# A change to a kernel

A Trainium2 kernel in raw Bass. Each change is traced through the code before it is run; then its result is given, and at the end why.

## The inputs

From the reference program:

~~~python
kernel_name = 'mk_adaln_ffn_d1_seqx_r8_fa4d2c'
_drawn_inputs = setup_inputs
def setup_inputs(seed: int=0):
    np.random.seed(seed)
    _w = jnp.asarray
    def _rec_inputs():
        import jax
        import jax.numpy as jnp
        _rk = jax.random.key(seed)
        x = -0.000125 + 0.9999 * jax.random.normal(jax.random.fold_in(_rk, 1), (128, 32, 512), jnp.float32)
        _lenS = 32 - jax.random.randint(jax.random.fold_in(_rk, 7), (128,), 0, max(1, 32 // 4) + 1, jnp.int32)
        _lenS2 = 32 - jax.random.randint(jax.random.fold_in(_rk, 8), (128,), 0, max(1, 32 // 4) + 1, jnp.int32)
        cond_128 = 0.0061147 + 1.02565 * jax.random.normal(jax.random.fold_in(_rk, 11), (128, 128), jnp.float32)
        fside_S_0 = -0.022604 + 0.987366 * jax.random.normal(jax.random.fold_in(_rk, 12), (32,), jnp.float32)
        return (x, cond_128, fside_S_0)
    x, cond_128, fside_S_0 = _rec_inputs()
    def _L0_cond_setup():
        import jax, jax.numpy as jnp
        import numpy as np
        from jax import lax
        N, C_IN, L = (32, 32, 512)
        C_OUT, K, GROUPS = (32, 9, 4)
        C_DIM, PAD, STRIDE = (128, 4, 1)
        key = jax.random.key(seed)
        k1, k2, k3, k4, k5 = jax.random.split(key, 5)
        x = jax.random.normal(k1, (N, C_IN, L), dtype=jnp.float32)
        c = jax.random.normal(k2, (N, C_DIM), dtype=jnp.float32)
        weight = jax.random.normal(k3, (C_OUT, C_IN // GROUPS, K), dtype=jnp.float32)
        c_weight = jax.random.normal(k4, (C_OUT, C_DIM), dtype=jnp.float32)
        bias = jax.random.normal(k5, (C_OUT,), dtype=jnp.float32)
        return {'x': x, 'c': c, 'weight': weight, 'c_weight': c_weight, 'bias': bias}
    _L0_cond_all = _L0_cond_setup()
    _L0_cond_in = {k: v for k, v in _L0_cond_all.items() if k in ('weight', 'c_weight')}
    del _L0_cond_all
    def _L0_ffn_setup():
        import jax, jax.numpy as jnp
        import numpy as np
        D = 512
        F = 1376
        B, S = (4, 256)
        key = jax.random.key(seed)
        k_x, k_g, k_u, k_d = jax.random.split(key, 4)
        scale = 0.02
        return {'x': jax.random.normal(k_x, (B, S, D), dtype=jnp.float32), 'W_gate': jax.random.normal(k_g, (F, D), dtype=jnp.float32) * scale, 'W_up': jax.random.normal(k_u, (F, D), dtype=jnp.float32) * scale, 'W_down': jax.random.normal(k_d, (D, F), dtype=jnp.float32) * scale}
    _L0_ffn_all = _L0_ffn_setup()
    _L0_ffn_in = {k: v for k, v in _L0_ffn_all.items() if k in ('W_gate', 'W_up', 'W_down')}
    del _L0_ffn_all
    return {'x': x, 'cond_128': cond_128, 'fside_S_0': fside_S_0, 'L0_cond_weight': _L0_cond_in['weight'], 'L0_cond_c_weight': _L0_cond_in['c_weight'], 'L0_ffn_W_gate': _L0_ffn_in['W_gate'], 'L0_ffn_W_up': _L0_ffn_in['W_up'], 'L0_ffn_W_down': _L0_ffn_in['W_down']}
def setup_inputs(seed=0):
    import zlib
    import numpy as np
    out = dict(_drawn_inputs(seed))
    spreads = {}
    factors = {}
    for name, (base, spread) in spreads.items():
        noise = np.random.default_rng([zlib.crc32(name.encode()), seed]).standard_normal(out[name].shape)
        drawn = base * np.exp(spread * noise) if base else spread * noise
        out[name] = jnp.asarray(drawn.astype(out[name].dtype))
    for name, factor in factors.items():
        out[name] = (out[name] * factor).astype(out[name].dtype)
    return out
~~~

## The kernel

This version passes the check below. Parts that the changes do not touch are left out, as marked.

~~~python
from contextlib import ExitStack
import concourse.bass as bass
from concourse import mybir
F32 = mybir.dt.float32
F32R = mybir.dt.float32r
BF16 = mybir.dt.bfloat16
ALU = mybir.AluOpType
ACT = mybir.ActivationFunctionType
P = 128
def adaln_ffn(nc, x, cond, bias, conv_w, ctx_w, w_gate, w_up, w_down, out):
    N, CH, L = x.shape
    _, CG, TAPS = conv_w.shape
    F = w_gate.shape[0]
    G = CH // CG
    PAD = TAPS // 2
    R = P // CG
    KC = L // P
    JJ = P // R
    WB = 4
    STEPS = L // R // WB
    TOK = WB * P
    OB = TOK // N
    FC = -(-F // P)
    HEAD_P = R - PAD
    HEAD0 = HEAD_P * CG
    HALO = TAPS - 1
    QN = HALO + R
    TB0 = (R - HALO) * CG
    ROW = L + PAD
    CPG = STEPS + 1
# ... lines 31 to 35 left out
    KINDS = 7
    RAW_A1, RAW_A2, K_S2, K_S1, K_S3, RAW_B2, K_S4 = range(KINDS)
# ... lines 38 to 49 left out
    NG = 3
    NNAT = 4
# ... lines 52 to 60 left out
    def down_at(g, f, half, part):
        return base(g) + PRODUCTS + 2 * f + part + (2 * FC if g == 0 and half == 1 else 0)
    TOTAL = base(G)
# ... lines 64 to 74 left out
    with ExitStack() as ctx:
        def sb(name, shape, dt=F32, stack=ctx):
            return stack.enter_context(nc.sbuf_tensor(name, shape, dt))
        def sem(name):
# ... lines 79 to 84 stand in the diff
        with ExitStack() as early:
            x_gate = sb("x_gate", [P, KC, P], F32, early)
            t_all = sb("t_all", [P, 4, 2, P], F32, early)
            up1 = sb("up1", [P, TOK], F32R, early)
            reorder = sb("reorder", [P, P], F32, early)
        g_hi = sb("g_hi", [P, NG, TOK], F32R)
        g_lo = sb("g_lo", [P, NG, TOK], F32R)
        stage = sb("stage", [P, KC, CG, P])
        mix = sb("mix", [P, 5, TOK])
        w_nat = sb("w_nat", [P, NNAT, ROW])
        xt_hi = sb("xt_hi", [P, (2 * WB + 1) * P], F32R)
        xt_lo = sb("xt_lo", [P, (2 * WB + 1) * P], F32R)
        x_in = sb("x_in", [P, CG, HALO + P + HALO])
        x_turn = sb("x_turn", [P, 2 * WB * P])
        win = sb("win", [P, JJ, P])
# ... lines 100 to 110 stand in the diff
        def paired(grp):
            return grp >= PAIRED
        def down_nat(f):
            return w_nat[:, (f + 2) % NDOWN, 0:L].rearrange("d (q f) -> d q f", q=KC)
        x_first = g_all[:, 0:KC - 1, :, :].rearrange("p i a t -> p i (a t)").rearrange("p i (c l) -> p i c l", c=CG)
        win_first = g_all[:, 3:3 + KC, :, :].rearrange("p i a t -> p i (a t)").rearrange("p i (w n) -> p i w n", w=JJ)
        s_first = {K_S1: g_all[:, 7, :, :], K_S2: g_all[:, 8, :, :], K_S3: g_all[:, 10, :, :], K_S4: g_all[:, 9, :, :]}
        blk_first = copy0.rearrange("n (b r c) -> n b r c", b=WB, r=R)
        res = g_all[:, 8:10, :, :].rearrange("p a b t -> p (a b) t")
        ctx_w_rep = res[:, 0, :].rearrange("d (g p o) -> d g p o", g=G, p=R)
        cond_nat = res[:, 1, 0:P]
        cond_t = res[:, 1, P:2 * P]
        ctx_w_nat = res[0:CH, 1, 256:384]
        conv_w_t = res[0:CG * TAPS, 1, 384:384 + 3 * CH // 2].bitcast(BF16).rearrange("k (a o) -> k a o", a=3)
        conv_w_nat = res[0:CH, 1, 432:432 + CG * TAPS]
        conv_w_rest = res[0:CG * TAPS, 2, 160:160 + 2 * CH].rearrange("k (a o) -> k a o", a=2)
        one = res[0:1, 2, 256:257]
        bias_col = res[:, 2, 448:448 + G]
# ... lines 129 to 133 left out
        banks = [ctx.enter_context(nc.psum_tensor(f"bank{n}", [P, TOK], F32)) for n in range(8)]
        chain_ps = (banks[0], banks[1])
        second_ps, third_ps = banks[2], banks[3]
        xt_ps, conv_ps, gate_ps, up_ps = banks[4:8]
        setup_a, setup_b = banks[1], banks[2]
# ... lines 139 to 144 left out
        consts = sem("consts")
        setup_t = sem("setup_t")
        ctx_w_ready = sem("ctx_w_ready")
        cond_ready = sem("cond_ready")
# ... lines 149 to 153 left out
        toep_done = sem("toep_done")
# ... lines 155 to 170 left out
        x_loaded = sem("x_loaded")
        x_blocked = sem("x_blocked")
        x_turned = sem("x_turned")
# ... lines 174 to 180 stand in the diff
        conv_out = sem("conv_out")
        staged = [sem(f"staged{i}") for i in range(KC)]
        s_done = {k: sem(f"s_done{k}") for k in (K_S1, K_S2, K_S3, K_S4)}
# ... lines 184 to 223 left out
        def slot_w(s, part, q, w):
            at = (2 * part + q) * P
            return ring[:, s % NS, at:at + w]
        def up1_w(part, q, w):
            at = (2 * part + q) * P
            return up1[:, at:at + w]
        def up1_half(part, w):
            return up1[:, 2 * part * P:2 * (part + 1) * P].rearrange("p (q f) -> p q f", q=2)[:, :, 0:w]
        def slot_half(s, part, w):
            return ring[:, s % NS, 2 * part * P:2 * (part + 1) * P].rearrange("p (q f) -> p q f", q=2)[:, :, 0:w]
# ... lines 234 to 241 left out
        def x_place(grp, i):
            return x_first[:, i - 1] if grp == 0 and i > 0 else x_in[:, :, HALO:HALO + P]
        def blocks(grp, k):
            return blk_first if grp == 0 and k % 2 == 1 else x_blk
        def copy_block(copy, grp, k):
            r0 = (k % 2) * WB * R
            copy(blocks(grp, k)[:, :, :, :], x_place(grp, k // 2)[:, :, r0:r0 + WB * R]
# ... lines 249 to 265 stand in the diff
            return ((w_hi, v_hi), (w_lo, v_hi), (w_hi, v_lo))
        def ahead(g, m):
            steps = (("split", RAW_A1), ("split", RAW_A2), ("split", RAW_B2), ("sum", K_S1), ("split", K_S1), ("sum", K_S3),
                     ("split", K_S3), ("sum", K_S2), ("split", K_S2), ("sum", K_S4), ("split", K_S4))
            n = m - (FC if g == 0 else 3)
            return steps[n] if g + 1 < G and 0 <= n < len(steps) else (None, None)
        def stage_window(queue, grp, i, w):
            queue.dma_start(stage[w * R:(w + 1) * R, i, :, :].rearrange("r o n -> r (o n)"), windows(grp, i)[:, w, :]
# ... lines 274 to 276 left out
        def _(sp):
            def load_x(grp, i):
                if grp > 0:
                    size = P + HALO if paired(grp) and i < KC - 1 else P
                    for quad in range(NB):
                        for c in range(CQ):
                            sp.dma_start(x_in[quad * QUAD:(quad + 1) * QUAD, c::CQ, HALO:HALO + size],
# ... lines 284 to 327 left out
            def stage_step(grp, k):
                sp.wait_ge(conv_out, CPG * grp + k + 2)
# ... lines 330 to 350 left out
            sp.wait_ge(conv_out, CPG - 1)
            for w in range(WB - 2):
                stage_window(sp, 0, KC - 1, w)
            sp.wait_ge(conv_out, CPG)
# ... lines 355 to 358 left out
            for g in range(G):
                if g > 0:
                    refill(product_at(g, 0, 0))
                for f in range(FC):
# ... lines 363 to 369 left out
                    if g + 1 < G and k in (1, 3, 5):
                        sp.wait_ge(x_turned, STEPS * (g + 1) + k + 1)
# ... lines 372 to 389 left out
                for m, (f, half) in enumerate(units(g)):
                    if g + 2 < G and m == (FC if g == 0 else 0):
                        sp.wait_ge(x_turned, STEPS * (g + 2))
# ... lines 393 to 399 left out
                    if g == 0 or half == 1:
                        for part in range(2):
                            refill(down_at(g, f, half, part))
# ... lines 403 to 407 left out
            for tt in range(2 * OB):
                sp.wait_ge(y_stored[tt], LD * G)
        @block.gpsimd
# ... lines 411 to 420 stand in the diff
            pool.affine_select(out=sel, in_=sel, compare_op=ALU.not_equal, fill=1.0, base=0,
                               pattern=[[-1, TAPS], [-TAPS, CG]], channel_multiplier=1).then_inc(consts, 1)
            def block_x(grp, k):
                pool.wait_ge(x_first_loaded[k // 2], LD)
                if k > 1:
                    pool.wait_ge(x_turned, k - 1)
# ... lines 427 to 441 left out
            def mix_t_lo(f):
                w = width(f)
                if f == 1:
                    pool.wait_ge(hc_done[K_S1], hc_count(0, 1))
# ... lines 446 to 450 left out
            def pad_x(grp):
                pool.wait_ge(x_turned, STEPS * grp + STEPS - 2)
                pool.memset(x_in[:, :, HALO + P:], 0.0).then_inc(x_padded, 1)
# ... lines 454 to 457 left out
            pool.tensor_copy(bias_rep.rearrange("a g (r o) -> a g r o", r=R),
                             bias_row.rearrange("a (g r o) -> a g r o", g=G, r=1).broadcast_to([1, G, R, CG])).then_inc(consts, 1)
            block_x(0, 1)
            block_x(0, 2)
            wrap(0)
            block_x(0, 3)
            block_x(0, 4)
# ... lines 465 to 471 stand in the diff
            mix_t(0)
            mix_t_lo(0)
            mix_h_first(0)
            mix_h_first(1)
            for g in range(G):
                for f in range(FC):
# ... lines 478 to 482 left out
                    if g + 1 < G and paired(g + 1) and f == STEPS - 1:
                        pad_x(g + 1)
        @block.tensor
        def _(pe):
            def keep_busy(*columns):
# ... lines 488 to 501 stand in the diff
            def ctx_products(groups):
# ... lines 503 to 509 stand in the diff
            def toep_products():
                pe.wait_ge(conv_w_ready, 1)
                for q in range(QN):
                    bank, at = (setup_a, setup_b)[q // (QN // 2)], (q % (QN // 2)) * CH
                    first = QN - 1 - q
                    for n in range(3):
                        mm = pe.matmul(bank[:, at:at + CH], select[:, first:first + R, :], conv_w_t[:, n, :],
                                       start=n == 0, stop=n == 2)
                mm.then_inc(toep_mm, 1)
            def turn_x(grp, k):
                if k == 0:
                    pe.wait_ge(x_blocked_first, 1)
                    pe.wait_ge(conv_w_ready, 1)
# ... lines 523 to 580 stand in the diff
            def turn_up(f):
                w = width(f)
                pe.wait_ge(nat_wrapped, 2 * f + 2)
# ... lines 584 to 587 left out
                for i in range(KC):
                    mm = pe.transpose(up_ps[:, i * P:i * P + w], w_nat[0:w, (2 * f + 1) % NNAT, PAD + i * P:PAD + (i + 1) * P], ident[0:w, 0:w])
                mm.then_inc(up_turned, 1)
            def down_bank(f):
                return gate_ps if f == 0 else (second_ps, chain_ps[1])[f % 2]
            def turn_down(f):
# ... lines 594 to 603 left out
                for q in range(KC):
                    mm = pe.transpose(down_bank(f)[0:w, q * P:(q + 1) * P], down_nat(f)[:, q, 0:w], ident[:])
                mm.then_inc(down_turned, 1)
            def product(g, f, kind):
                n, w, s = FC * g + f, width(f), product_at(g, f, kind)
                bank = (chain_ps[f % 2], second_ps, chain_ps[f % 2], third_ps, chain_ps[f % 2], chain_ps[f % 2], third_ps)[kind]
# ... lines 610 to 643 left out
                for q in range(2):
                    if f == (1 if g == 0 else 0):
                        pe.wait_ge(hc_done[kind], hc_count(g, q, kind))
                    for t, (wt, hv) in enumerate(terms(slot_w(s, 0, q, w), slot_w(s, 1, q, w), hc_hi[:, kind, q, :], hc_lo[:, kind, q, :])):
                        mm = pe.matmul(bank[0:w, :], wt, hv, start=fresh and q == 0 and t == 0, stop=q == 1 and t == 2,
                                       skip_group_check=not fresh)
                mm.then_inc(product_done[kind], 1)
            def plain(operand, weights, bank, half, q, done):
# ... lines 652 to 655 left out
                else:
                    w_hi, w_lo = (slot_w(product_at(0, 0, weights), part, q, w) for part in range(2))
                for t, (wt, hv) in enumerate(terms(w_hi, w_lo, hc_hi[:, operand, q, :], hc_lo[:, operand, q, :])):
                    mm = pe.matmul(bank[0:w, :], wt, hv, start=half == 0 and q == 0 and t == 0, stop=half == 1 and q == 1 and t == 2,
                                   skip_group_check=True)
                if q == 1 and done is not None:
# ... lines 662 to 668 stand in the diff
                    pe.wait_ge(conv_out, CPG - 1)
                    pe.wait_ge(w_made[K_S4], 1)
                plain(RAW_A1, None, third_ps, 0, q, product_done[5])
                plain(RAW_B1, RAW_A1, chain_ps[0], 0, q, product_done[0])
                if q == 0:
                    pe.wait_ge(conv_out, CPG)
                plain(RAW_B1, None, conv_ps, 0, q, product_done[4])
            def second_half(q):
# ... lines 677 to 679 left out
                plain(RAW_A2, K_S4, third_ps, 1, q, product_done[3])
                plain(RAW_B2, RAW_A2, chain_ps[0], 1, q, product_done[1])
                plain(RAW_B2, K_S4, conv_ps, 1, q, product_done[6])
            def down(g, m):
# ... lines 684 to 688 left out
                else:
                    for part in range(2):
                        s = down_at(g, f, half, part)
                        pe.wait_ge(slot_loaded[s % NS], LD * loads_in_slot(s))
                if f == 0 and half == 0:
                    if g > 0:
                        pe.wait_ge(y_added, 2 * OB * g)
                    else:
# ... lines 697 to 703 stand in the diff
                    if g == 0:
                        pe.wait_ge(down_made, FC)
                wd_hi, wd_lo = (ring[0:w, down_at(g, f, half, part) % NS, :] for part in range(2))
                for tt in range(OB):
                    at = slice(tt * P, (tt + 1) * P)
                    hi, lo = g_hi[0:w, u % NG, at], g_lo[0:w, u % NG, at]
                    for t, (gs, wd) in enumerate(((hi, wd_hi), (hi, wd_lo), (lo, wd_hi))):
                        mm = pe.matmul(acc(half, tt)[:], gs, wd, start=f == 0 and t == 0, stop=f == FC - 1 and t == 2)
                    if f == FC - 1 and tt < OB - 1:
                        mm.then_inc(y_done, 1)
                mm.then_inc(down_done, 1)
            turn_conv_w()
            keep_busy(P, P, P)
            toep_products()
# ... lines 718 to 731 stand in the diff
                    turn_gate(0)
                if k == 2:
                    turn_up(0)
# ... lines 735 to 742 left out
            for g in range(G):
                conv = g + 1 < G
# ... lines 745 to 781 left out
        def _(act):
            def hi(dst, src):
                return act.activation(dst, src, ACT.Copy)
            def split_toep(grp):
                if grp == 0:
                    act.wait_ge(toep_done, 2)
                else:
                    act.wait_ge(conv_done, CPG * grp)
                if grp == 1:
                    act.wait_ge(toep_mm, 2)
                    hi(toep[:, 1:G, HALO:2 * HALO, :], xt_ps[:, 0:(G - 1) * HALF].rearrange("p (g q o) -> p g q o", g=G - 1, o=CG)).then_inc(toep_done, 1)
                    act.wait_ge(toep_done, 3)
                if paired(grp):
                    for at in (0, P):
# ... lines 796 to 803 stand in the diff
                last = hi(xt_hi[:, 0:2 * WB * P], x_turn[:])
# ... lines 805 to 819 stand in the diff
                    act.wait_ge(used, count)
                    act.wait_ge(slot_stored[s % NS], LD * made_in_slot(s - NS))
            def w_raw(f, kind, src):
                s = product_at(0, f, kind)
                take_slot(s)
                hi(slot_half(s, 0, width(f)), src).then_inc(w_hi_done, 1)
            def w_mixed(f, kind):
# ... lines 827 to 829 left out
                hi(slot_half(s, 0, width(f)), t_all[:, T_OF[kind], :, 0:width(f)]).then_inc(w_hi_done, 1)
            def prepare(f, part):
                w = width(f)
                if part == 0:
# ... lines 834 to 837 left out
                    hi(x_gate[:, :, 0:w], gate_ps[:].rearrange("p (i f) -> p i f", i=KC)[:, :, 0:w]).then_inc(gate_kept, 1)
# ... lines 839 to 852 left out
            def split_down(f):
# ... lines 854 to 857 left out
                bank = gate_ps if f == 0 else (second_ps, chain_ps[1])[f % 2]
                hi(ring[0:w, down_at(0, f, 0, 0) % NS, :], bank[0:w, :]).then_inc(down_hi_done, 1)
            def split_h(g, kind, q):
# ... lines 861 to 867 left out
                elif kind >= K_S1:
                    act.wait_ge(conv_done, CPG)
                elif kind == K_S2:
                    act.wait_ge(product_done[4], 1)
                hi(dst, src).then_inc(hc_hi_done[kind], 1)
            def split_b1(q):
                act.wait_ge(staged[q], STAGED)
                hi(hc_part(hc_hi, RAW_B1, q), staged_at(1, 0, q)).then_inc(hc_hi_done[RAW_B1], 1)
# ... lines 876 to 881 left out
            def copy_chain(n, f, kind):
                done, to, copied = {0: (product_done[0], copy0, copied0), 2: (product_done[2], copy2, copied2),
# ... lines 884 to 893 left out
                hi(to[0:w], chain_ps[f % 2][0:w, :]).then_inc(copied, 1)
# ... lines 895 to 903 left out
            def split_g(g, m):
# ... lines 905 to 914 left out
                hi(g_hi[0:w, u % NG, :], g_all[0:w, f, half, :]).then_inc(g_hi_done, 1)
            def keep_ctx(n, groups):
                act.wait_ge(ctx_mm, n + 1)
                for g in groups:
                    last = act.activation(ctxb[:, g, :], ctx_bank(g)[:, g * P:(g + 1) * P], ACT.Identity, bias=bias_col[:, g:g + 1])
                last.then_inc(ctx_done, 1)
# ... lines 921 to 942 stand in the diff
                    split_h(0, RAW_A1, k - 6)
                    split_b1(k - 6)
                if k == 6:
                    keep_ctx(2, range(1, G))
            act.wait_ge(conv_out, CPG - 1)
            for w in range(WB - 2, WB):
                stage_window(act, 0, KC - 1, w)
            act.wait_ge(conv_out, CPG)
            for w in range(JJ - 2, JJ):
# ... lines 952 to 961 left out
            for kind in (K_S1, K_S2):
# ... lines 963 to 967 left out
            for g in range(G):
                conv = g + 1 < G
                if g > 0:
                    copy_chain(FC * g, 0, 0)
                for f in range(1 if g == 0 else 0, FC):
                    n, k = FC * g + f, f - lag(g)
                    more = g == 0 and f + 1 < FC
                    last = f == FC - 1
                    if more:
                        prepare(f + 1, 0)
# ... lines 978 to 985 stand in the diff
                            split_down(0)
                    copy_chain(n, f, 2)
                    silu_a(n, f)
                    if conv and 0 <= k < STEPS and not more:
                        split_pairs(g + 1, k)
                    if last:
# ... lines 992 to 995 left out
                    if g == 0 and k == 0:
                        split_toep(1)
# ... lines 998 to 1000 left out
                    if conv and 0 <= k < STEPS and more:
# ... lines 1002 to 1018 left out
        def _(dve):
            def lo(dst, src, hi_part):
                return dve.tensor_tensor(dst, src, hi_part.bitcast(F32), ALU.subtract)
            def copy_ctx_w():
                dve.wait_ge(ctx_mm, 1)
                dve.tensor_copy(ctx_w_rep, up_ps[:, 0:CH].rearrange("d (g a o) -> d g a o", g=G, a=1)
                                .broadcast_to([P, G, R, CG])).then_inc(ctx_w_ready, 1)
            def split_conv_w():
                dve.wait_ge(setup_t, 1)
                for n in range(3):
                    rest = xt_ps[0:CG * TAPS, 0:CH] if n == 0 else conv_w_rest[:, n - 1, :]
                    last = dve.tensor_copy(conv_w_t[:, n, :], rest)
                    if n < 2:
                        last.then_inc(setup_t, 1)
# ... lines 1033 to 1035 left out
                last.then_inc(conv_w_ready, 1)
            def read_toep():
                dve.wait_ge(toep_mm, 1)
                q0 = QN // 2
# ... lines 1040 to 1071 stand in the diff
                for half in range(2 if paired(grp) else 1):
                    at = l0 + half * HALO
                    last = dve.transpose(x_turn[:, half * WB * P:(half + 1) * WB * P],
# ... lines 1075 to 1092 stand in the diff
                lo(slot_half(s, 1, w), src, slot_half(s, 0, w)).then_inc(w_made[kind], 1)
            def prepare(f, part):
                w = width(f)
                up = up_ps[:].rearrange("p (i f) -> p i f", i=KC)
                if part == 0:
                    w_lo(f, RAW_A1, x_gate[:, 0:2, 0:w])
                    w_lo(f, RAW_A2, x_gate[:, 2:4, 0:w])
                elif part == 1:
                    if f == 0:
                        dve.wait_ge(w_hi_done, w_hi_count(f, K_S4))
                        lo(up1_half(1, w), up[:, 0:2, 0:w], up1_half(0, w))
                    w_lo(f, K_S4, up[:, 2:4, 0:w])
                    if f > 0:
                        dve.wait_ge(w_made[K_S1], f)
# ... lines 1107 to 1112 left out
                elif f in BY_VECTOR:
                    w_lo(f, K_S1, t_all[:, T1, :, 0:w])
                    w_lo(f, K_S2, t_all[:, T2, :, 0:w])
            def split_down(f):
                w = width(f)
                dve.wait_ge(down_hi_done, f + 1)
                bank = gate_ps if f == 0 else (second_ps, chain_ps[1])[f % 2]
                lo(ring[0:w, down_at(0, f, 0, 1) % NS, :], bank[0:w, :], ring[0:w, down_at(0, f, 0, 0) % NS, :]).then_inc(down_made, 1)
            def read_head(grp):
                dve.wait_ge(ctx_done, 1 if grp == 0 else 2)
                dve.wait_ge(conv_done, CPG * grp + 1)
                if paired(grp):
                    rows = slice(HEAD0 - HALF, HALF)
                    dve.tensor_tensor(head[HEAD0:P, :], conv_ps[rows, 0:P], ctxb[rows, grp, :], ALU.add).then_inc(conv_lo_out, 1)
# ... lines 1127 to 1133 stand in the diff
                if k % 2 == 0 and grp > 0:
                    dve.wait_ge(staged[(i - 1) % KC], STAGED * (grp if i == 0 else grp + 1))
# ... lines 1136 to 1145 stand in the diff
                last.then_inc(conv_out, 1)
            def read_pairs(grp, k):
                i = k // 2
                if k % 2 == 0:
                    dve.wait_ge(staged[(i - 1) % KC], STAGED * (grp if i == 0 else grp + 1))
                dve.wait_ge(conv_done, CPG * grp + k + 2)
                lower, upper = slice(0, HALF), slice(HALF, P)
                halves = ((conv_ps, lower, upper), (xt_ps, upper, lower))
                w0 = k % 2 * WB
                to = [windows(grp, i)[mine, w0:w0 + WB, :] for _, mine, _ in halves]
                for n, (bank, mine, other) in enumerate(halves):
                    dve.tensor_tensor(to[n], bank[other, :].rearrange("p (w n) -> p w n", w=WB),
                                      ctxb[other, grp:grp + 1, :].broadcast_to([HALF, WB, P]), ALU.add).then_inc(conv_lo_out, 1)
                for n, (bank, mine, other) in enumerate(halves):
                    dve.wait_ge(conv_lo_out, (2 * STEPS + 2) * (grp - PAIRED) + 2 * k + n + 2)
                    last = dve.tensor_tensor(to[n], bank[mine, :].rearrange("p (w n) -> p w n", w=WB), to[n], ALU.add)
                if k == STEPS - 1:
                    last.then_inc(conv_lo_out, 1)
                    dve.wait_ge(conv_lo_out, (2 * STEPS + 2) * (grp - PAIRED + 1))
                    last = dve.tensor_copy(windows(grp, i)[HEAD0:P, JJ - 1, :], head[HEAD0:P, :])
                last.then_inc(conv_out, 1)
            def mix_h_first(kind, q):
                a1, a2, b1, b2 = (staged_at(half, side, q) for half in range(2) for side in range(2))
                s = {k: by_channel(s_first[k][:, q, :]) for k in s_first}
                if kind == K_S1:
                    dve.wait_ge(staged[q], STAGED)
                    dve.wait_ge(staged[2 + q], STAGED)
                    dve.tensor_tensor(s[K_S1], b1, b2, ALU.add).then_inc(s_done[K_S1], 1)
                elif kind == K_S2:
                    dve.wait_ge(ctx_mm, 3)
                    dve.wait_ge(s_done[K_S1], q + 1)
                    dve.tensor_tensor(s[K_S2], s[K_S1], a1, ALU.subtract).then_inc(s_done[K_S2], 1)
# ... lines 1178 to 1181 left out
            def mix_h(g, kind, q):
                a1, a2, b1, b2 = (staged_at(half, side, q) for half in range(2) for side in range(2))
                if kind == K_S1:
                    dve.wait_ge(staged[q], STAGED * (g + 1))
                    dve.wait_ge(hc_done[RAW_B2], hc_count(g, q))
                    dve.tensor_tensor(b2, b1, b2, ALU.add).then_inc(s_done[K_S1], 1)
                elif kind == K_S3:
                    dve.wait_ge(staged[q], STAGED * (g + 1))
                    dve.wait_ge(s_done[K_S1], hc_count(g, q))
# ... lines 1191 to 1199 left out
            def split_h(g, kind, q):
                dve.wait_ge(hc_hi_done[kind], hc_count(g, q, kind))
                lo(hc_part(hc_lo, kind, q), hc_source(g, kind, q), hc_part(hc_hi, kind, q)).then_inc(hc_done[kind], 1)
            def split_b1(q):
                dve.wait_ge(hc_hi_done[RAW_B1], q + 1)
                lo(hc_part(hc_lo, RAW_B1, q), staged_at(1, 0, q), hc_part(hc_hi, RAW_B1, q)).then_inc(hc_done[RAW_B1], 1)
# ... lines 1206 to 1217 left out
            def up_b(n, f):
                dve.wait_ge(copied4, n)
                w = width(f)
                dve.tensor_tensor(copy4[0:w], third_ps[0:w, :], copy4[0:w], ALU.add).then_inc(up_b_done, 1)
            def up_a(n, f):
                dve.wait_ge(product_done[6], n + 1)
                w = width(f)
                dve.tensor_tensor(copy2[0:w], third_ps[0:w, :], copy2[0:w], ALU.add).then_inc(up_a_done, 1)
# ... lines 1226 to 1237 left out
            def split_g(g, m):
# ... lines 1239 to 1241 left out
                lo(g_lo[0:w, u % NG, :], g_all[0:w, f, half, :], g_hi[0:w, u % NG, :]).then_inc(g_lo_done, 1)
            def add_residual(g, half):
                for tt in range(OB):
                    at = half * OB + tt
                    dve.wait_ge(res_loaded[at], LD * (g + 1))
                    if tt < OB - 1:
                        dve.wait_ge(y_done, 2 * (OB - 1) * g + (OB - 1) * half + tt + 1)
                    else:
                        dve.wait_ge(down_done, UNITS * g + units(g).index((FC - 1, half)) + 1)
# ... lines 1251 to 1264 stand in the diff
                    split_b1(0)
                read_conv(0, k)
                if 1 <= k <= 3:
# ... lines 1268 to 1279 left out
            for kind in (K_S1, K_S2):
# ... lines 1281 to 1287 left out
            for g in range(G):
                conv = g + 1 < G
                for f in range(1 if g == 0 else 0, FC):
                    n, k = FC * g + f, f - lag(g)
                    more = g == 0 and f + 1 < FC
                    last = f == FC - 1
# ... lines 1294 to 1364 left out
~~~

## The check

Each version is built for the chip and then run in the instruction-level simulator with its race detector on. The run must end, and the outputs must be finite and agree with the reference within bounds. A version can fail by a data race, a semaphore race, a deadlock, NaN or inf, wrong values, a read of memory that it has not written, or a refusal by the build. The simulator fills memory that was never written with NaN and refuses most reads of bytes that still belong to an earlier tile.

## Change 1, to the kernel above

~~~diff
--- before.py
+++ after.py
@@ -79,6 +79,9 @@
             return ctx.enter_context(nc.semaphore(name))
         saved = nc.dram_tensor("saved", [SAVED, P, TOK], F32, kind="Internal").ap()
         g_all = sb("g_all", [P, FC, 2, TOK])
+        with ExitStack() as early:
+            sb("hc_ahead", [P, K_S1, 2, TOK], F32, early)
+            xt_first = sb("xt_first", [P, STEPS * WB * P], F32, early)
         hc_hi = sb("hc_hi", [P, KINDS, 2, TOK], F32R)
         hc_lo = sb("hc_lo", [P, KINDS, 2, TOK], F32R)
         ring = sb("ring", [P, NS, TOK], F32R)
@@ -100,11 +103,11 @@
         head = sb("head", [P, P])
         ctxb = sb("ctxb", [P, G, P])
         toep = sb("toep", [P, G, QN, CG])
-        conv_t = sb("conv_t", [P, 4 * P], F32R)
+        conv_t = sb("conv_t", [P, 3 * P // 2], F32R)
         ident = sb("ident", [P, P])
         copy0, copy2, copy4, act_a, act_b = (mix[:, n, :] for n in range(5))
         x_blk = x_turn[:, 0:WB * P].rearrange("n (b r c) -> n b r c", b=WB, r=R)
-        ta_hi, ta_lo, tb_hi, tb_lo = (conv_t[:, n * P:(n + 1) * P] for n in range(4))
+        t_here, t_behind = toep[:, 0, HALO:QN, :], x_turn[:, WB * P:(WB + 1) * P]
         PAIRED = 1
         HALF = P // 2
         pair_even, pair_odd = conv_t[:, 0:P], conv_t[:, HALF:HALF + P]
@@ -174,7 +177,7 @@
         x_padded = sem("x_padded")
         conv_lo_out = sem("conv_lo_out")
         xt_hi_done = sem("xt_hi_done")
-        xt_lo_done = sem("xt_lo_done")
+        xt_done = sem("xt_done")
         t_hi_done = sem("t_hi_done")
         t_lo_done = sem("t_lo_done")
         conv_done = sem("conv_done")
@@ -249,17 +252,13 @@
                  .rearrange("n c (b r) -> n b r c", r=R)).then_inc(x_blocked_first if grp == 0 and k == 0 else x_blocked, 1)
         QUAD = 32
         NB, CQ = P // QUAD, CG // (P // QUAD)
-        def x_split_from(grp, k):
-            return xt_bank(grp, k)[:] if grp == 0 else x_turn[:, 0:WB * P]
-        def xt_at(grp, k):
-            return (k if grp == 0 else k % 2) * WB * P
-        xt_first = [part[:, K_S1:, :, :].rearrange("p k q t -> p (k q t)") for part in (hc_hi, hc_lo)]
-        def xt(grp):
-            return xt_first if grp == 0 else (xt_hi[:], xt_lo[:])
+        xt = (xt_hi[:], xt_lo[:])
         def xt_bank(grp, k):
             return chain_ps[0] if grp == 0 and k % 2 == 1 else xt_ps
-        def conv_bank(grp, k):
-            return third_ps if grp == 0 and k % 2 == 0 else conv_ps
+        def conv_bank(k):
+            return third_ps if k % 2 == 0 else conv_ps
+        def head_bank(grp):
+            return gate_ps[:, 2 * P:3 * P] if grp == 0 else conv_ps[:, 0:P]
         def windows(grp, i):
             return win_first[:, i] if grp == 0 else win
         def terms(w_hi, w_lo, v_hi, v_lo):
@@ -411,10 +410,9 @@
         def _(pool):
             pool.memset(ident[:], 0.0).then_inc(consts, 1)
             pool.memset(select_f32, 0.0).then_inc(consts, 1)
-            pool.memset(tb_hi[:, 0:TB0].bitcast(F32), 0.0).then_inc(consts, 1)
-            pool.memset(tb_lo[:, 0:TB0].bitcast(F32), 0.0).then_inc(consts, 1)
+            pool.memset(t_behind[:, 0:TB0], 0.0).then_inc(consts, 1)
             pool.memset(one, 1.0).then_inc(consts, 1)
-            pool.wait_ge(consts, 5)
+            pool.wait_ge(consts, 4)
             pool.affine_select(out=ident[:], in_=ident[:], compare_op=ALU.not_equal, fill=1.0, base=0,
                                pattern=[[-1, P]], channel_multiplier=1).then_inc(consts, 1)
             sel = select[:, R - 1:R - 1 + TAPS, :]
@@ -465,7 +463,7 @@
             block_x(0, 5)
             block_x(0, 6)
             block_x(0, 7)
-            pool.wait_ge(consts, 8)
+            pool.wait_ge(consts, 7)
             pool.tensor_copy(reorder[:].rearrange("p (m r) -> p m r", r=R), ident[:].rearrange("p (r m) -> p m r", r=R)).then_inc(consts, 1)
             pool.memset(x_in[:, :, 0:HALO], 0.0).then_inc(consts, 1)
             wrap(1)
@@ -488,14 +486,14 @@
                 for n in columns:
                     pe.matmul(third_ps[:, 0:n], ident[:], ident[:, 0:n], start=True, stop=True)
             def turn_conv_w():
-                pe.wait_ge(consts, 7)
+                pe.wait_ge(consts, 6)
                 pe.wait_ge(small_in, LD)
                 pe.transpose(xt_ps[0:CG * TAPS, 0:CH], conv_w_nat, ident[0:CH, 0:CH]).then_inc(setup_t, 1)
             def turn_ctx():
                 pe.wait_ge(ctx_in, 2 * LD)
                 pe.transpose(up_ps[:, 0:CH], ctx_w_nat, ident[0:CH, 0:CH])
                 pe.transpose(gate_ps[:, 0:P], cond_nat, ident[:])
-                pe.wait_ge(consts, 8)
+                pe.wait_ge(consts, 7)
                 for g in range(G):
                     mm = pe.matmul(gate_ps[:, P + g:P + g + 1], bias_rep[:, g, :], one, start=True, stop=True, skip_group_check=True)
                 mm.then_inc(ctx_mm, 1)
@@ -503,7 +501,7 @@
                 pe.wait_ge(ctx_w_ready, 1)
                 pe.wait_ge(cond_ready, 1)
                 if groups[0] > 0:
-                    pe.wait_ge(t_lo_done, 1)
+                    pe.wait_ge(toep_done, 2)
                 for g in groups:
                     mm = pe.matmul(ctx_bank(g)[:, g * P:(g + 1) * P], ctx_w_rep[:, g, :, :], cond_t, start=True, stop=True)
                 mm.then_inc(ctx_mm, 1)
@@ -523,58 +521,56 @@
                 else:
                     pe.wait_ge(x_blocked, k)
                 if k > 1:
-                    pe.wait_ge(xt_lo_done, k - 1)
+                    pe.wait_ge(xt_done, max(k - 1, 2))
                 for b in range(WB):
                     mm = pe.transpose(xt_bank(grp, k)[:, b * P:(b + 1) * P], blocks(grp, k)[:, b, :, :], ident[:])
                 mm.then_inc(x_turned, 1)
             def reorder_toep():
                 pe.wait_ge(toep_done, 2)
-                pe.wait_ge(consts, 9)
-                pe.wait_ge(xt_lo_done, STEPS)
+                pe.wait_ge(consts, 8)
+                pe.wait_ge(xt_done, STEPS)
                 for grp in range(1, G):
                     mm = pe.matmul(xt_ps[:, (grp - 1) * HALF:grp * HALF], reorder[:], toep[:, grp, HALO:2 * HALO, :], start=True, stop=True)
                 mm.then_inc(toep_mm, 1)
             def conv_head(grp):
+                if grp == 0:
+                    pe.wait_ge(t_hi_done, 1)
+                    pe.wait_ge(xt_done, 2)
+                    pe.matmul(head_bank(0), t_behind, xt_first[:, 0:P], start=True, stop=True, skip_group_check=True).then_inc(conv_done, 1)
+                    return
                 if grp > 1:
                     pe.wait_ge(y_added, 2 * OB * (grp - 1))
-                pe.wait_ge(t_lo_done, grp + 1)
-                pe.wait_ge(xt_lo_done, STEPS * grp + 1)
+                pe.wait_ge(t_lo_done, grp)
+                pe.wait_ge(xt_done, STEPS * grp + 1)
                 if grp == 1:
                     pe.wait_ge(g_done[1], 1)
-                elif grp > 1:
+                else:
                     pe.wait_ge(conv_out, CPG * grp)
-                if paired(grp):
-                    for n, v in enumerate(xt(grp)):
-                        mm = pe.matmul(conv_ps[:, 0:P], pair_odd, v[:, 2 * WB * P:], start=n == 0, stop=n == 1)
-                else:
-                    for n, (t, v) in enumerate(terms(tb_hi, tb_lo, *xt(grp))):
-                        mm = pe.matmul(conv_ps[:, 0:P], t[:], v[:, 0:P], start=n == 0, stop=n == 2)
+                for n, v in enumerate(xt):
+                    mm = pe.matmul(head_bank(grp), pair_odd, v[:, 2 * WB * P:], start=n == 0, stop=n == 1)
                 mm.then_inc(conv_done, 1)
             def paired_step(grp, k):
-                pe.wait_ge(xt_lo_done, STEPS * grp + k + 1)
+                pe.wait_ge(xt_done, STEPS * grp + k + 1)
                 pe.wait_ge(conv_out, CPG * grp + k + 1)
                 for half, (bank, t) in enumerate(((conv_ps, pair_even), (xt_ps, pair_odd))):
-                    for n, v in enumerate(xt(grp)):
+                    for n, v in enumerate(xt):
                         mm = pe.matmul(bank[:], t, v[:, half * WB * P:(half + 1) * WB * P], start=n == 0, stop=n == 1)
                 mm.then_inc(conv_done, 1)
-            def conv_step(grp, k):
-                bank = conv_bank(grp, k)
-                if grp > 0 or k > 0:
-                    pe.wait_ge(conv_out, CPG * grp + k + (grp > 0))
-                at = xt_at(grp, k)
-                for n, (t, v) in enumerate(terms(ta_hi, ta_lo, *xt(grp))):
-                    pe.matmul(bank[:], t[:], v[:, at:at + WB * P], start=n == 0, stop=False)
+            def conv_step(k):
+                if k > 1:
+                    pe.wait_ge(conv_out, k)
+                at = k * WB * P
+                pe.matmul(conv_bank(k)[:], t_here, xt_first[:, at:at + WB * P], start=True, stop=False)
                 cols = (WB if k < STEPS - 1 else WB - 1) * P
-                pe.wait_ge(xt_hi_done, STEPS * grp + min(k + 2, STEPS))
-                pe.wait_ge(xt_lo_done, STEPS * grp + min(k + 2, STEPS))
-                for n, (t, v) in enumerate(terms(tb_hi, tb_lo, *xt(grp))):
-                    mm = pe.matmul(bank[:, 0:cols], t[:], v[:, at + P:at + P + cols], start=False, stop=n == 2)
-                mm.then_inc(conv_done, 1)
+                pe.wait_ge(xt_done, min(k + 2, STEPS))
+                pe.matmul(conv_bank(k)[:, 0:cols], t_behind, xt_first[:, at + P:at + P + cols], start=False, stop=True).then_inc(conv_done, 1)
             def turn_gate(f):
                 w = width(f)
                 pe.wait_ge(nat_wrapped, 2 * f + 1)
                 if f > 0:
                     pe.wait_ge(gate_kept, f)
+                else:
+                    pe.wait_ge(conv_out, 1)
                 for i in range(KC):
                     mm = pe.transpose(gate_ps[:, i * P:i * P + w], w_nat[0:w, 2 * f % NNAT, PAD + i * P:PAD + (i + 1) * P], ident[0:w, 0:w])
                 mm.then_inc(gate_turned, 1)
@@ -662,7 +658,7 @@
                     mm.then_inc(done, 1)
             def first_half(q):
                 if q == 0:
-                    pe.wait_ge(t_lo_done, 1)
+                    pe.wait_ge(toep_done, 2)
                     pe.wait_ge(w_made[RAW_A1], 1)
                 plain(RAW_A1, RAW_A1, second_ps, 0, q, None)
                 if q == 0:
@@ -697,7 +693,7 @@
                         pe.wait_ge(t_done[T2], FC)
                     if g + 1 < G:
                         pe.wait_ge(conv_out, CPG * (g + 2))
-                        pe.wait_ge(xt_lo_done, STEPS * (g + 2))
+                        pe.wait_ge(xt_done, STEPS * (g + 2))
                 elif f == 0:
                     pe.wait_ge(g_done[0], FC * (g + 1))
                     pe.wait_ge(silu_b_done, FC * (g + 1))
@@ -718,14 +714,14 @@
             turn_ctx()
             turn_x(0, 0)
             turn_x(0, 1)
-            keep_busy(HALF)
-            ctx_products((0,))
             conv_head(0)
             turn_x(0, 2)
             for k in range(STEPS):
                 if k == 4:
                     ctx_products(range(1, G))
-                conv_step(0, k)
+                conv_step(k)
+                if k == 0:
+                    ctx_products((0,))
                 if k + 3 < STEPS:
                     turn_x(0, k + 3)
                 if k == 1:
@@ -796,8 +792,7 @@
                         last = hi(conv_t[:, at:at + HALF], toep[:, grp:grp + 1, HALO:2 * HALO, :])
                     last.then_inc(t_hi_done, 1)
                     return
-                hi(ta_hi[:], toep[:, grp:grp + 1, HALO:QN, :])
-                hi(tb_hi[:, TB0:P], toep[:, grp:grp + 1, 0:HALO, :]).then_inc(t_hi_done, 1)
+                hi(t_behind[:, TB0:P], toep[:, grp:grp + 1, 0:HALO, :]).then_inc(t_hi_done, 1)
             def split_pairs(grp, k):
                 act.wait_ge(conv_done, CPG * grp + (k + 1 if k > 0 else 0))
                 act.wait_ge(x_turned, STEPS * grp + k + 1)
@@ -805,15 +800,9 @@
                 if k == 0:
                     last = hi(xt_hi[:, 2 * WB * P:], head[:])
                 last.then_inc(xt_hi_done, 1)
-            def split_x(grp, k):
-                if grp > 0:
-                    act.wait_ge(conv_done, CPG * grp + (k if k >= 2 else 0))
-                act.wait_ge(x_turned, STEPS * grp + k + 1)
-                at = xt_at(grp, k)
-                last = hi(xt(grp)[0][:, at:at + WB * P], x_split_from(grp, k))
-                if grp > 0 and k % 2 == 0 and k > 0:
-                    last = hi(xt_hi[:, 2 * WB * P:], x_turn[:, 0:P])
-                last.then_inc(xt_hi_done, 1)
+            def keep_x(k):
+                act.wait_ge(x_turned, k + 1)
+                hi(xt_first[:, k * WB * P:(k + 1) * WB * P], xt_bank(0, k)[:]).then_inc(xt_done, 1)
             def take_slot(s):
                 if s >= NS:
                     used, count = last_use(s - NS)
@@ -921,22 +910,22 @@
             act.dma_start(ctx_w_nat, ctx_w).then_inc(ctx_in, LD)
             act.dma_start(cond_nat, cond).then_inc(ctx_in, LD)
             act.dma_start(bias_row, bias.rearrange("(a o) -> a o", a=1)).then_inc(bias_loaded, LD)
-            act.wait_ge(consts, 7)
+            act.wait_ge(consts, 6)
             act.activation(head[0:1, 0:1], ident[0:1, 0:1], ACT.Silu)
             act.wait_ge(x_first_loaded[0], LD)
             copy_block(hi, 0, 0)
             act.wait_ge(toep_mm, 1)
             hi(toep[:, :, 0:QN // 2, :], setup_a[:, 0:QN // 2 * CH].rearrange("p (q g o) -> p g q o", g=G, o=CG)).then_inc(toep_done, 1)
             split_toep(0)
-            split_x(0, 0)
+            keep_x(0)
             act.wait_ge(ctx_mm, 1)
             hi(bias_col, gate_ps[:, P:P + G])
             hi(cond_t, gate_ps[:, 0:P]).then_inc(cond_ready, 1)
-            split_x(0, 1)
-            keep_ctx(1, (0,))
             for k in range(STEPS):
                 if k + 2 < STEPS:
-                    split_x(0, k + 2)
+                    if k == 1:
+                        keep_ctx(1, (0,))
+                    keep_x(k + 2)
                 if 1 <= k <= 4:
                     prepare(0, k - 1)
                 if k >= 6:
@@ -978,8 +967,6 @@
                         prepare(f + 1, 1)
                     if conv and k == 0 and g > 0:
                         split_toep(g + 1)
-                    if conv and 0 <= k < STEPS and not paired(g + 1):
-                        split_x(g + 1, k)
                     if last:
                         split_g(g, 0)
                         if g == 0:
@@ -1040,32 +1027,22 @@
                 dve.tensor_copy(toep[:, :, q0:QN, :], setup_b[:, 0:q0 * CH].rearrange("p (q g o) -> p g q o", g=G, o=CG)
                                 ).then_inc(toep_done, 1)
             def split_toep(grp):
-                if grp == 0:
-                    dve.wait_ge(toep_done, 2)
                 dve.wait_ge(t_hi_done, grp + 1)
-                t = [part[:].rearrange("p (q o) -> p q o", o=CG) for part in (ta_lo, ta_hi, tb_lo, tb_hi)]
-                if grp == 0:
-                    q0 = QN // 2
-                    in_bank = [part[:, 0:q0 * CH].rearrange("p (q g o) -> p g q o", g=G, o=CG)[:, grp, :, :] for part in (setup_a, setup_b)]
-                    lo(t[0][:, 0:q0 - HALO, :], in_bank[0][:, HALO:q0, :], t[1][:, 0:q0 - HALO, :])
-                    lo(t[0][:, q0 - HALO:, :], in_bank[1][:, :, :], t[1][:, q0 - HALO:, :])
-                    lo(t[2][:, R - HALO:, :], in_bank[0][:, 0:HALO, :], t[3][:, R - HALO:, :]).then_inc(t_lo_done, 1)
-                elif paired(grp):
-                    part = [conv_t[:, at:at + HALF].rearrange("p (q o) -> p q o", o=CG) for at in (0, HALF)]
-                    lo(part[1], toep[:, grp, HALO:2 * HALO, :], part[0]).then_inc(t_lo_done, 1)
-                else:
-                    lo(t[0], toep[:, grp, HALO:QN, :], t[1])
-                    lo(t[2][:, R - HALO:, :], toep[:, grp, 0:HALO, :], t[3][:, R - HALO:, :]).then_inc(t_lo_done, 1)
+                part = [conv_t[:, at:at + HALF].rearrange("p (q o) -> p q o", o=CG) for at in (0, HALF)]
+                lo(part[1], toep[:, grp, HALO:2 * HALO, :], part[0]).then_inc(t_lo_done, 1)
+            def keep_x(k):
+                dve.wait_ge(x_turned, k + 1)
+                dve.tensor_copy(xt_first[:, k * WB * P:(k + 1) * WB * P], xt_bank(0, k)[:]).then_inc(xt_done, 1)
             def turn_x(grp, k):
                 dve.wait_ge(x_loaded, LD * CG * (KC * (grp - 1) + k // 2 + 1))
                 if grp == 1 and k == 0:
                     dve.wait_ge(x_turned, STEPS)
                 else:
-                    dve.wait_ge(xt_lo_done, STEPS * grp + k)
+                    dve.wait_ge(xt_done, STEPS * grp + k)
                 l0 = HALO + k % 2 * WB * R
                 if paired(grp):
                     if k == 0:
-                        dve.wait_ge(consts, 10)
+                        dve.wait_ge(consts, 9)
                         dve.transpose(head[:], x_in[:, :, 0:R].rearrange("p m (w r) -> p w m r", r=R))
                     if k == STEPS - 1:
                         dve.wait_ge(x_padded, grp - PAIRED + 1)
@@ -1075,18 +1052,11 @@
                                          x_in[:, :, at:at + WB * R].rearrange("p m (w r) -> p w m r", r=R))
                 last.then_inc(x_turned, 1)
             def split_pairs(grp, k):
-                dve.wait_ge(xt_hi_done, STEPS * grp + k + 1)
+                dve.wait_ge(xt_hi_done, STEPS * (grp - 1) + k + 1)
                 last = lo(xt_lo[:, 0:2 * WB * P], x_turn[:], xt_hi[:, 0:2 * WB * P])
                 if k == 0:
                     last = lo(xt_lo[:, 2 * WB * P:], head[:], xt_hi[:, 2 * WB * P:])
-                last.then_inc(xt_lo_done, 1)
-            def split_x(grp, k):
-                dve.wait_ge(xt_hi_done, STEPS * grp + k + 1)
-                at = xt_at(grp, k)
-                last = lo(xt(grp)[1][:, at:at + WB * P], x_split_from(grp, k), xt(grp)[0][:, at:at + WB * P])
-                if grp > 0 and k % 2 == 0 and k > 0:
-                    last = lo(xt_lo[:, 2 * WB * P:], x_turn[:, 0:P], xt_hi[:, 2 * WB * P:])
-                last.then_inc(xt_lo_done, 1)
+                last.then_inc(xt_done, 1)
             def w_lo(f, kind, src):
                 s, w = product_at(0, f, kind), width(f)
                 dve.wait_ge(w_hi_done, w_hi_count(f, kind))
@@ -1127,7 +1097,7 @@
                     dve.wait_ge(conv_lo_out, (2 * STEPS + 2) * (grp - PAIRED) + 1)
                     dve.tensor_tensor(head[HEAD0:P, :], conv_ps[HEAD0:P, 0:P], head[HEAD0:P, :], ALU.add).then_inc(conv_out, 1)
                     return
-                dve.tensor_tensor(head[HEAD0:P, :], conv_ps[HEAD0:P, 0:P], ctxb[HEAD0:P, grp, :],
+                dve.tensor_tensor(head[HEAD0:P, :], head_bank(0)[HEAD0:P, :], ctxb[HEAD0:P, grp, :],
                                   ALU.add).then_inc(conv_out, 1)
             def read_conv(grp, k):
                 i = k // 2
@@ -1136,10 +1106,10 @@
                 dve.wait_ge(conv_done, CPG * grp + k + 2)
                 to = windows(grp, i)
                 w0, n = (k % 2) * WB, WB if k < STEPS - 1 else WB - 1
-                last = dve.tensor_tensor(to[:, w0:w0 + n, :], conv_bank(grp, k)[:, 0:n * P].rearrange("p (w n) -> p w n", w=n),
+                last = dve.tensor_tensor(to[:, w0:w0 + n, :], conv_bank(k)[:, 0:n * P].rearrange("p (w n) -> p w n", w=n),
                                          ctxb[:, grp:grp + 1, :].broadcast_to([P, n, P]), ALU.add)
                 if k == STEPS - 1:
-                    dve.tensor_tensor(to[0:HEAD0, JJ - 1, :], conv_bank(grp, k)[0:HEAD0, n * P:(n + 1) * P],
+                    dve.tensor_tensor(to[0:HEAD0, JJ - 1, :], conv_bank(k)[0:HEAD0, n * P:(n + 1) * P],
                                       ctxb[0:HEAD0, grp, :], ALU.add)
                     dve.wait_ge(conv_out, CPG * grp + 1)
                     last = dve.tensor_copy(to[HEAD0:P, JJ - 1, :], head[HEAD0:P, :])
@@ -1251,14 +1221,10 @@
                     dve.tensor_tensor(res_at(at), acc(half, tt)[:], res_at(at), ALU.add).then_inc(y_added, 1)
             split_conv_w()
             read_toep()
+            keep_x(1)
             copy_ctx_w()
-            split_toep(0)
-            split_x(0, 0)
-            split_x(0, 1)
             read_head(0)
             for k in range(STEPS):
-                if k + 2 < STEPS:
-                    split_x(0, k + 2)
                 if k == STEPS - 2:
                     split_h(0, RAW_A1, 0)
                 if k == STEPS - 1:
~~~

### Trace

1. The diff in order.
   - New early `xt_first` and `hc_ahead`, under `hc_hi`.
   - `conv_t` shrinks to 192 columns; `t_here` is in `toep`, `t_behind` in `x_turn`.
   - `xt_lo_done` becomes `xt_done`.
   - `conv_bank` drops `grp`; `head_bank(0)` is `gate_ps[:, 2P:3P]`.
   - Pool drops one memset, so the `consts` counts fall by one.
   - PE: `ctx_products`, `turn_x`, `conv_head`, `conv_step`, `turn_gate` and the call order change.
   - ACT and DVE: `split_x` becomes `keep_x`; `split_toep(0)` keeps only the copy to `t_behind`.
   - Waits on `t_lo_done`, `xt_hi_done` and `xt_done` are rebased.

2. Sizes: CG=8, R=16, KC=4, JJ=8, STEPS=8, G=4, HALO=8, QN=24, TB0=64, HEAD0=96, CPG=9. `hc_ahead` takes 3*2*512*4 = 12 KiB and `xt_first` 8*4*128*4 = 16 KiB, 28 KiB together, exactly `hc_hi` (7*2*512*4). So `xt_first` lies on kinds 3 to 6, the bytes the old `xt_first[0]` used. Who writes there early? The `split_h` branch `kind >= K_S1` waits `conv_done` CPG = 9, after the last conv step. RAW_A1 is kind 0. RAW_B1's index is unprinted, but the old code kept x data on the same bytes during `split_b1`. No space is added.

3. `conv_t`: the writes cover 0:64, 128:192 (hi) and 64:128 (lo). `pair_even` reads 0:128 and `pair_odd` 64:192. All fit in 192 columns.

4. `consts`: four memsets make 4, the two affine_selects 5 and 6, bias_rep 7, reorder 8, the x_in memset 9. The waits 4, 6, 7, 8, 9 match. The `t_behind[:, 0:64]` zeros are among the first four, and `pe.wait_ge(consts, 6)` follows them.

5. `xt_done` has two incrementing engines in group 0. Can the count mislead? ACT gives `keep_x(0)`, DVE gives `keep_x(1)`. ACT's `keep_x(2)` needs `x_turned` 3, and PE's `turn_x(0, 2)` waits `max(1, 2)` = 2. So value 2 means exactly both. Afterwards only ACT increments, 3 to 8. Trip k=3 reuses `chain_ps[0]` after `keep_x(1)`; k=4 waits 3, which is `keep_x(2)` on `xt_ps`; k=7 waits 6, which is `keep_x(5)`. Each bank is free in time. Groups 1 and up add 8 each by `split_pairs`, matching `STEPS * grp + k + 1`. `xt_hi_done` starts at 0 for group 1 and uses `grp - 1`; `t_lo_done` starts at 1 for group 1. Both match.

6. `conv_step`: k=0 reads columns 0:512 and 128:640 after `xt_done` 2. k=7 reads 3584:4096 and 3712:4096 after 8. Bank reuse: k=2 waits `conv_out` 2 (head plus `read_conv(0,0)`) before `third_ps`; k=7 waits 7, which is `read_conv(0,5)`. `t_here` comes from ACT's and DVE's toep copies; `conv_head(0)` waits `t_hi_done`, whose ACT producer waited `toep_done` 2, so both copies are covered. Operands are all F32 in SBUF with a 512-column output, one bank.

7. `t_behind` is `x_turn[:, 512:640]`. Does `turn_x(1, 0)` overwrite it while group 0 still convolves? The DVE call is in unprinted lines. It also writes `head`, which `read_conv(0, 7)` still copies out on the same queue, so it must stand after that read. `read_conv(0, 7)` waits `conv_done` 9, after the last read of `t_behind`. `x_blk` is only 0:512, so it does not meet it.

8. Deadlock in the new order? PE reaches `turn_x(0, 1)` without `ctx_w_ready`, so DVE's `keep_x(1)` before `copy_ctx_w` is served. PE then needs `xt_done` 2, runs `conv_head(0)`, `turn_x(0, 2)`, `conv_step(0)` and `ctx_products((0,))`. ACT has set `cond_ready` before the loop and runs `keep_x(2)` at k=0; `keep_ctx(1, ...)` at k=1 meets `ctx_mm` 2. `read_head(0)` follows `ctx_done` 1, and `turn_gate(0)` waits `conv_out` 1. No cycle. `ctx_products` for groups 1 to 3 and `first_half` wait `toep_done` 2; the removed DVE split was the other reader of the setup banks.

9. `conv_head(0)` now writes `gate_ps`. Who else is in that bank? `turn_ctx` writes `gate_ps[:, 0:P]` and `[:, P:P+G]`, and ACT reads them with `hi(bias_col, gate_ps[:, P:P + G])` and `hi(cond_t, gate_ps[:, 0:P])`. Columns 0:132 and 256:384 are disjoint, so no bytes collide. All of it is one 2 KiB bank, bank 6, on all partitions.

10. Are those reads ordered before the new matmul? PE's waits are `t_hi_done` 1 and `xt_done` 2. ACT's queue is `split_toep(0)` (t_hi_done), `keep_x(0)` (xt_done), then `act.wait_ge(ctx_mm, 1)` and the two reads of `gate_ps`. ACT's increments of both semaphores that PE waits for come before the reads, and `ctx_mm` 1 was given before `turn_x(0, 0)`. The signal after the reads is `cond_ready`, waited only in `ctx_products`. The old order called `ctx_products((0,))` before `conv_head(0)`, and that head lay in `conv_ps`; the diff moves it after `conv_step(0)`. Thus PE's write and ACT's reads of bank 6 have no order either way. The Trainium skill's PSUM page says a TensorE write and a ScalarE read of one bank and quadrant at once raise a collision even on disjoint columns, and that PSUM is to be guarded by bank and quadrant.

11. Could timing hide it? `keep_x(1)` on DVE starts after a later transpose group, so the two ACT copies may finish first, but no semaphore says so. The later users are ordered: DVE's head read gates `turn_gate(0)` through `conv_out` 1. `ctx_products((0,))` waits `cond_ready`, and `read_head` waits `ctx_done`.

12. Forecast: counts, aliases and progress hold. The one open place is bank 6: `conv_head(0)` against ACT's copies to `bias_col` and `cond_t`, unordered on every schedule though disjoint in columns. A detector that judges PSUM by bank reports a data race there first. One that judges by bytes or by actual overlap in time would let it through.

Verdict before the run: it fails with a data race (chance of passing: 36 in 100).

### Result

The version failed with a data race.

~~~text
PsumBankConflict: PSUM bank conflict (core 0): PE WRITE(bank6) and the earlier Activation READ(bank6) both use PSUM bank 6, partitions 0-31, and nothing orders them: the earlier instruction is Activation instruction #10 and engine PE is only synchronized with Activation instructions through #8.
Prior Instruction I-6151 : ACT Activation out=[dt.float32@g_all_set+8832:[[11264, 128], [1, 128]]] in=[dt.float32@bank6_set:[[512, 128], [1, 128]], 0, 1, 0] func=ActivationFunctionType.Copy  update:S[cond_ready]++1
Current Instruction I-1831 :  PE Matmult wait:S[xt_done]>=2 out=[dt.float32@bank6_set+256:[[512, 128], [1, 128]]] in=[dt.float32@xt_first_set:[[4096, 128], [1, 128]], dt.float32@x_turn_set+512:[[1024, 128], [1, 128]]] start_tensor_calc=True stop_tensor_calc=True tile_size=(128, 128) tile_position=(0, 0)  update:S[conv_done]++1
~~~

## Trying a fix

Step 10 found it: the PE write to bank6 is `conv_head(0)`, whose last wait is `xt_done` 2; Activation #10 is the `cond_t` copy, and PE is ordered only through #8. The head must wait for `cond_ready`, the signal on that copy.

~~~diff
--- before.py
+++ after.py
@@ -536,4 +536,5 @@
                 if grp == 0:
                     pe.wait_ge(t_hi_done, 1)
+                    pe.wait_ge(cond_ready, 1)
                     pe.wait_ge(xt_done, 2)
                     pe.matmul(head_bank(0), t_behind, xt_first[:, 0:P], start=True, stop=True, skip_group_check=True).then_inc(conv_done, 1)
~~~

`cond_ready` comes with the later of ACT's two reads of `gate_ps`, so both precede the head's write. ACT reaches it after `x_turned` 1 and `ctx_mm` 1, which PE gives before `conv_head(0)`, so no cycle arises. No count or space changes. The remaining risk is a second fault behind this one: the bank returned by `ctx_bank(0)` and several later waits stand in left-out lines. Chance of passing: 84 in 100.

The patched version passed the check.

The run confirms that the wait for `cond_ready` cures the race, and this check found no second fault behind it; the patched version was not run on a chip. The order is the one the bank needs. Given up is an overlap: `conv_head(0)`, and behind it in PE's queue `turn_x(0, 2)` and `conv_step(0)`, stay behind ACT's two `gate_ps` copies. The same wait in `ctx_products((0,))` is now redundant.

## Why change 1 failed

The rule is that accesses of two engines to one bank and 32-partition quadrant need an order, whatever the columns; the message applies it, and the Trainium skill's PSUM page states it. Before the change the head lay in `conv_ps`, bank 5, not in the bank that ACT's two copies read, and the wait for `cond_ready` already stood ahead of it in PE's queue.

On a chip, a write and a read that overlap there give error 1004 and mostly wrong data for the reader. Whether these two overlap in time is not shown.

The trace in hindsight. The forecast was right. Steps 9 and 10 decided it and hold: the first puts both accesses in bank 6, the second finds no wait between them. Step 7 rests on left-out lines: the place of DVE's `turn_x(1, 0)` call is inferred from its write to `head`. Step 2 leaves RAW_B1's index unprinted. The result settles step 12's doubt: this detector orders PSUM by bank and partitions, so disjoint columns did not save the pair. Step 11's timing remark decides nothing, since the detector asks for an order.

To carry over. When a result moves into a PSUM bank that another engine still reads or writes in the same 32-partition quadrants, or a call that held a wait moves behind that write, find the signal raised after that engine's last earlier access there, in any column, and check that the writer has waited for it, directly or through a chain of waits.
